# A change to a kernel

A Trainium2 kernel in raw Bass for eight cores. Each change is traced through the code before it is run; then its result is given, and at the end why.

## The inputs

From the reference program:

~~~python
kernel_name = 'mk_seq_postln_d1_jaxref_1024_ab2f21'
~~~

The reference program's inputs, by name, type and shape, before any split over the cores:

~~~text
L0_attn_x: float32 [4, 4096, 1024]
L0_attn_wq: float32 [1024, 1024]
L0_attn_wk: float32 [1024, 1024]
L0_attn_wv: float32 [1024, 1024]
L0_attn_wgq: float32 [1024, 512]
L0_attn_wgk: float32 [1024, 512]
L0_attn_wgv: float32 [1024, 512]
L0_attn_r_out_w: float32 [512, 1024]
L0_attn_gate_local_w: float32 [16, 64]
L0_attn_gate_remote_w: float32 [16, 64]
L0_attn_w_out: float32 [1024, 1024]
L0_ffn_router_w: float32 [8, 1024]
L0_ffn_router_b: float32 [8]
L0_ffn_lang_w: float32 [4, 1024]
L0_ffn_lang_b: float32 [4]
L0_ffn_w1: float32 [8, 1024, 4096]
L0_ffn_b1: float32 [8, 4096]
L0_ffn_w2: float32 [8, 4096, 1024]
L0_ffn_b2: float32 [8, 1024]
~~~

## The kernel

This version passes the check below. Parts that the changes do not touch are left out, as marked.

~~~python
from contextlib import ExitStack
import numpy as np
import ml_dtypes
import concourse.bass as bass
import concourse.mybir as mybir
from concourse.bass_utils import run_bass_kernel_spmd
F32 = mybir.dt.float32
BF16 = mybir.dt.bfloat16
I32 = mybir.dt.int32
AF = mybir.ActivationFunctionType
ALU = mybir.AluOpType
AX = mybir.AxisListType.X
BF16NP = ml_dtypes.bfloat16
D = 1024
# ... lines 15 to 51 left out
def build_program():
# ... lines 53 to 92 left out
    with es:
# ... lines 94 to 103 left out
        PS = es.enter_context(nc.psum_tensor("ps", [128, 4096], F32))
        PB = [PS[:, 512 * i:512 * i + 512] for i in range(8)]
# ... lines 106 to 115 left out
        wo_t = sba("wo_t", [128, 8192], BF16)
# ... lines 117 to 124 left out
        x1bb = sba("x1bb", [128, D], BF16)
# ... lines 126 to 128 left out
        id_f = sba("id_f", [128, 128], F32)
# ... lines 130 to 136 left out
        ln_s = sba("ln_s", [128, 8], F32)
# ... lines 138 to 165 left out
        x1_tc = [x1_t0, x1_t1]
# ... lines 167 to 171 left out
        combT = sba("combT", [128, D], BF16)
# ... lines 173 to 275 left out
        t_wo = sem("t_wo")
        t_x1t = sem("t_x1t")
        t_rt = sem("t_rt")
# ... lines 279 to 290 left out
        s_x1 = sem("s_x1")
        s_x1b = sem("s_x1b")
        s_x1t = sem("s_x1t")
# ... lines 294 to 318 left out
        v_x1t = sem("v_x1t")
        v_lg = sem("v_lg")
        v_rl = sem("v_rl")
        v_oh = sem("v_oh")
        v_pos = sem("v_pos")
# ... lines 324 to 336 left out
        def tensor_program(t):
            t.wait_ge(d_id, 32)
            def x_transposes(k, n):
# ... lines 340 to 345 left out
                for dc in range(8):
                    ins = t.transpose(bank[:, :].bitcast(BF16)[:, dc * 128:(dc + 1) * 128],
                                      xb[n % XR][:, dc * 128:(dc + 1) * 128], id_b[:, :])
                ins.then_inc(t_xt, 1)
            def pooled(i):
                j = i - 2
                t.wait_ge(d_xb[i % XR], 16 * (i // XR + 1))
                for nh in range(2):
                    ins = t.matmul(PB[6 + nh][0:64, :], poolw[:, 62 - 2 * j:126 - 2 * j],
                                   xb[i % XR][:, nh * 512:(nh + 1) * 512], start=(j == 0), stop=(j == 31))
# ... lines 356 to 360 left out
            def keys(G, first, mc, lo, n):
                bank = proj_bank(G, first)
                for kc in range(8):
                    ins = t.matmul(bank[:, 0:n], W0[:, kc * 1024 + mc * 128:kc * 1024 + mc * 128 + 128],
                                   xT[:, kc * 1280 + lo:kc * 1280 + lo + n], start=(kc == 0), stop=(kc == 7))
                ins.then_inc(t_p, 1)
            def queries(G, first, dc, lo):
                bank = proj_bank(G, first)
                for kc in range(8):
                    ins = t.matmul(bank[:, :], W1[:, kc * 1024 + dc * 128:kc * 1024 + dc * 128 + 128],
                                   xT[:, kc * 1280 + lo:kc * 1280 + lo + 512], start=(kc == 0), stop=(kc == 7))
                ins.then_inc(t_p, 1)
            def vals(G, first, pos, nh):
                bank = proj_bank(G, first)
                for kc in range(8):
                    ins = t.matmul(bank[:, :], xT[:, kc * 1280 + pos * 128:kc * 1280 + pos * 128 + 128],
                                   W0[:, kc * 1024 + nh * 512:kc * 1024 + nh * 512 + 512],
                                   start=(kc == 0), stop=(kc == 7))
                ins.then_inc(t_p, 1)
            def gates():
                for tt in range(8):
                    for kc in range(8):
                        ins = t.matmul(PB[4][:, tt * 32:(tt + 1) * 32],
                                       QT[:, kc * 1024 + tt * 128:kc * 1024 + tt * 128 + 128],
                                       Wg[:, kc * 32:(kc + 1) * 32], start=(kc == 0), stop=(kc == 7))
                ins.then_inc(t_gate, 1)
            def lat_queries(m, p, lo):
                for kc in range(8):
                    ins = t.matmul(PB[p][:, :], W1[:, kc * 512 + p * 128:kc * 512 + p * 128 + 128],
                                   xT[:, kc * 1280 + lo:kc * 1280 + lo + 512], start=(kc == 0), stop=(kc == 7))
# ... lines 391 to 393 left out
                t.wait_ge(s_gq, z + 1)
                if z >= 2:
                    t.wait_ge(s_le, z - 1)
                t.matmul(PB[4 + p % 2][:, :], GKbd[:, p * 128:(p + 1) * 128], GQT[:, p * 512:(p + 1) * 512],
                         start=True, stop=True).then_inc(t_ls, 1)
            def lat_values(m, p):
                z = 4 * m + p
                t.wait_ge(v_lm, z + 1)
                if z >= 1:
                    t.wait_ge(v_lat, z)
                t.matmul(PB[6][:, :], onesbd[:, :], eP[z % 2][:, :], start=True, stop=True)
                t.matmul(PB[7][:, :], GVbd[:, p * 128:(p + 1) * 128], eP[z % 2][:, :],
                         start=True, stop=True).then_inc(t_ll, 1)
            def lat_out(m, i):
                tc = 4 * m + i
                if i >= 2:
                    t.wait_ge(v_rem, tc - 1)
                for nh in range(2):
                    for p in range(4):
                        ins = t.matmul(PB[2 * (i % 2) + nh][:, :],
                                       latT[:, p * 512 + i * 128:p * 512 + i * 128 + 128],
                                       ro_t[:, p * 1024 + nh * 512:p * 1024 + nh * 512 + 512],
                                       start=(p == 0), stop=(p == 3))
                ins.then_inc(t_rem, 1)
            def latent(b):
                for n in range(2):
                    m = 2 * b + n
                    lo = 512 * n + (256 if b == 0 else 0)
                    if n == 1:
                        t.wait_ge(v_rem, 4 * m)
                    lat_queries(m, 0, lo)
                    lat_queries(m, 1, lo)
                    lat_scores(m, 0)
                    lat_queries(m, 2, lo)
                    lat_scores(m, 1)
                    lat_values(m, 0)
                    lat_queries(m, 3, lo)
                    lat_scores(m, 2)
                    lat_values(m, 1)
                    lat_scores(m, 3)
                    lat_values(m, 2)
                    lat_values(m, 3)
                    t.wait_ge(v_lat, 4 * m + 4)
                    for i in range(4):
                        lat_out(m, i)
            def scores(tc, h):
                u = 16 * tc + h
                if u >= 3:
                    t.wait_ge(s_ex, u - 2)
                po = 64 * (h % 2)
                for c in range(3):
                    pos = ring(tc - 2 + c)
                    ins = t.matmul(PB[u % 3][:, c * 128:(c + 1) * 128],
                                   KT[po:po + 64, (h // 2) * 1280 + pos * 128:(h // 2) * 1280 + pos * 128 + 128],
                                   QT[po:po + 64, (h // 2) * 1024 + (tc % 8) * 128:
                                      (h // 2) * 1024 + (tc % 8) * 128 + 128], start=True, stop=True)
                ins.then_inc(t_st, 1)
            def values(tc, h):
                u = 16 * tc + h
                g = 0 if h < 6 else (1 if h < 11 else 2)
                first = PVG[g][0]
                gp = 3 * tc + g
                t.wait_ge(v_mk, u + 1)
                if h == first and gp >= 2:
                    t.wait_ge(v_pvg, gp - 1)
                for c in range(3):
                    pos = ring(tc - 2 + c)
                    ins = t.matmul(PB[3 + gp % 2][:, (h - first) * 65:(h - first) * 65 + 65],
                                   Pt[u % 4][:, c * 128:(c + 1) * 128],
                                   V[:, pos * 1040 + h * 65:pos * 1040 + h * 65 + 65],
                                   start=(c == 0), stop=(c == 2))
                ins.then_inc(t_pv, 1)
            def heads_transposed(tc):
                t.wait_ge(v_pvg, 3 * tc + 3)
                if tc >= 1:
                    t.wait_ge(v_x1t, tc)
                bank = PB[5][:, :].bitcast(BF16)
                for dc in range(8):
                    ins = t.transpose(bank[:, dc * 128:(dc + 1) * 128],
# ... lines 473 to 479 stand in the diff
                if tc >= 1:
                    t.wait_ge(s_x1t, tc)
# ... lines 482 to 512 stand in the diff
                t.matmul(PB[7][:, 64:96], tri[:, 128:256], cumx[:, :], start=False,
                         stop=True).then_inc(t_pos, 1)
            def local(b):
                t.wait_ge(v_rem, 8 * b + 8)
# ... lines 517 to 532 stand in the diff
                values(8 * b + 7, 15)
            for i in range(10):
                x_transposes(i, i)
                if i >= 2:
                    pooled(i)
            G = 0
            t.wait_ge(v_xt, 10)
            t.wait_ge(d_wk, 16)
            def other_tokens(G):
                if G % 2 == 0 and G < 48:
                    pooled(10 + G // 2)
            for lo, n in ((0, 512), (512, 512), (1024, 256)):
                for mc in range(8):
                    keys(G, 0, mc, lo, n)
                    other_tokens(G)
                    G += 1
            t.wait_ge(d_wq, 16)
            for n in range(2):
                for dc in range(8):
                    queries(G, 0, dc, 256 + 512 * n)
                    other_tokens(G)
                    G += 1
            t.wait_ge(d_wv, 16)
            for pos in range(10):
                for nh in range(2):
                    vals(G, 0, pos, nh)
                    other_tokens(G)
                    G += 1
            t.wait_ge(d_wg, 16)
            t.wait_ge(v_p, NP0)
            gates()
            t.wait_ge(v_xp, 1)
            bank = PB[5][:, :].bitcast(BF16)
            for dc in range(8):
                ins = t.transpose(bank[:, dc * 64:(dc + 1) * 64], xpb[0:64, dc * 128:(dc + 1) * 128],
                                  id_b[0:64, 0:64])
            ins.then_inc(t_xp, 1)
            t.wait_ge(v_xpT, 1)
            t.wait_ge(d_wgk, 16)
            for gc in range(4):
                for kc in range(8):
                    ins = t.matmul(PB[6][:, gc * 128:(gc + 1) * 128],
                                   wgk_t[:, kc * 512 + gc * 128:kc * 512 + gc * 128 + 128],
                                   xpT2[:, kc * 128:(kc + 1) * 128], start=(kc == 0), stop=(kc == 7))
            ins.then_inc(t_gk, 1)
            t.wait_ge(d_wgv, 16)
            for kc in range(8):
                ins = t.matmul(PB[7][:, :], xpT2[:, kc * 128:(kc + 1) * 128],
                               wgv_t[:, kc * 512:(kc + 1) * 512], start=(kc == 0), stop=(kc == 7))
            ins.then_inc(t_gv, 1)
            t.wait_ge(d_wgq, 16)
            t.wait_ge(d_const, 16 * 9)
            t.wait_ge(v_gk, 1)
            t.wait_ge(v_gv, 1)
            t.wait_ge(s_gate, 1)
            t.wait_ge(d_ro, 16)
            latent(0)
            local(0)
            t.wait_ge(s_ex, 128)
            t.wait_ge(v_pvg, 24)
            for k in range(10, 18):
                x_transposes(k, k + 24)
            t.wait_ge(v_xt, 18)
            t.wait_ge(d_wk2, 16)
            def last_tiles(k):
                if k == 0:
                    x1_transposed(6)
                elif k == 1:
                    heads_transposed(7)
                elif k == 2:
                    router(6)
                elif k == 4:
                    out_proj(7)
                elif k == 11:
                    x1_transposed(7)
                elif k == 13:
                    router(7)
            for n in range(2):
                for mc in range(8):
# ... lines 612 to 615 left out
            for n in range(2):
                for dc in range(8):
                    queries(G, NP0, dc, 512 * n)
                    G += 1
            t.wait_ge(d_wv2, 16)
            for pos in range(8):
                for nh in range(2):
                    vals(G, NP0, pos, nh)
# ... lines 624 to 628 left out
            t.wait_ge(v_lg, 8)
            latent(1)
            local(1)
            x1_transposed(14)
            heads_transposed(15)
            router(14)
            out_proj(15)
            x1_transposed(15)
            router(15)
            positions(3)
            t.wait_ge(v_pos, 4)
            t.matmul(PB[7][:, 96:104], tri[:, 128:256], cumb[:, :], start=True,
                     stop=True).then_inc(t_cnt, 1)
            def transposed_tokens(s):
                for u in range(NSUB):
# ... lines 644 to 649 left out
                    for kc in range(8):
                        ins = t.transpose(bank[:, kc * 128:(kc + 1) * 128],
                                          xg[k][:, kc * 128:(kc + 1) * 128], id_b[:, :])
                    ins.then_inc(t_xT, 1)
            transposed_tokens(0)
            for g in range(NE):
                for j in range(SG):
                    s = g * SG + j
                    t.wait_ge(v_xT, NSUB * (s + 1))
                    for c in range(4):
# ... lines 660 to 662 left out
                        for q in (2 * c, 2 * c + 1):
                            if 8 * s + q >= 4:
                                t.wait_ge(s_gelu, 8 * s + q - 3)
                            for fq in range(4):
                                f8 = 4 * (q % 2) + fq
                                for kc in range(8):
                                    ins = t.matmul(PB[q % 4][:, fq * 128:(fq + 1) * 128],
                                                   w1A[:, c * 8192 + (f8 * 8 + kc) * 128:
                                                       c * 8192 + (f8 * 8 + kc) * 128 + 128],
                                                   xTs[s % 2][:, kc * BT:(kc + 1) * BT],
                                                   start=(kc == 0), stop=(kc == 7))
# ... lines 674 to 676 left out
                for j in range(SG):
                    s = g * SG + j
                    t.wait_ge(s_gelu, 8 * (s + 1))
                    for u in range(NSUB):
# ... lines 681 to 687 left out
                        for c in range(4):
# ... lines 689 to 692 left out
                            for f8 in range(8):
                                f = 8 * c + f8
                                for nh in range(2):
                                    ins = t.matmul(PB[bank + nh][:, :],
                                                   hT[j][:, f * BT + u * 128: f * BT + u * 128 + 128],
                                                   w2B[:, c * 8192 + f8 * 1024 + nh * 512:
                                                       c * 8192 + f8 * 1024 + nh * 512 + 512],
# ... lines 700 to 704 left out
        def vector_program(v):
# ... lines 706 to 724 left out
            def query_copy(G, dc, n):
                v.wait_ge(t_p, G + 1)
                v.tensor_copy(QT[:, dc * 1024 + n * 512:dc * 1024 + (n + 1) * 512],
                              PB[G % 4][:, :]).then_inc(v_p, 1)
            def value_copy(G, pos, nh):
                v.wait_ge(t_p, G + 1)
                v.tensor_copy(V[:, pos * 1040 + nh * 520:pos * 1040 + nh * 520 + 520]
# ... lines 732 to 811 left out
            def heads_copy(tc):
                v.wait_ge(t_ct, tc + 1)
                v.tensor_copy(combT[:, :], PB[5][:, :].bitcast(BF16)).then_inc(v_ct, 1)
            def residual(tc):
                v.wait_ge(t_wo, tc + 1)
                v.wait_ge(d_xre[tc % 2], 16 * (tc // 2 + 1))
                v.scalar_tensor_tensor(x1_tc[tc % 2][:, :], x1_tc[tc % 2][:, :], 1.0, PS[:, 3072:4096],
                                       ALU.mult, ALU.add, accum_out=ln_s[:, 0:1]).then_inc(v_sum, 1)
                v.wait_ge(v_sum, tc + 1)
                v.tensor_scalar(ln_s[:, 1:2], ln_s[:, 0:1], -1.0 / 1024, None, ALU.mult).then_inc(v_nm1, 1)
            def shift(tc):
                v.wait_ge(s_rsd, tc + 1)
                v.wait_ge(v_nm1, tc + 1)
                v.tensor_tensor(ln_s[:, 5:6], ln_s[:, 1:2], ln_s[:, 4:5], ALU.mult).then_inc(v_nmr1, 1)
            def x1_copy(tc):
                v.wait_ge(t_x1t, 2 * tc + 1)
                v.tensor_copy(x1Tf[:, 0:512], PB[5][:, :]).then_inc(v_x1t, 1)
            def logits(tc):
                v.wait_ge(t_rt, tc + 1)
                v.tensor_tensor(lg[:, (tc % 4) * 12:(tc % 4) * 12 + 12], PB[7][:, 0:12], lrb[:, :],
                                ALU.add).then_inc(v_lg, 1)
# ... lines 833 to 848 left out
                own += 1
                v.wait_ge(v_own, own)
                v.tensor_tensor(e8(rl)[:, :, 0:4], lp3[:, :, 0:4], lp3[:, :, 1:5], ALU.add)
                v.tensor_tensor(e8(rl)[:, :, 4:8], lp3[:, :, 0:4], lp3[:, :, 1:5], ALU.add).then_inc(v_own, 1)
                own += 1
                v.wait_ge(v_own, own)
                v.scalar_tensor_tensor(e8(rl), e8(rl), 0.1, lg3[:, :, 4:12], ALU.mult, ALU.add).then_inc(v_rl, 1)
                return own
            def best(own, dst, mx, src):
                v.reduce_max(mx[:, :], e8(src), axis=AX).then_inc(v_own, 1)
                own += 1
                v.wait_ge(v_own, own)
                v.tensor_tensor(e8(key), e8(src), over(mx[:, :], 8), ALU.is_ge).then_inc(v_own, 1)
                own += 1
                v.wait_ge(v_own, own)
                v.tensor_tensor(e8(key), e8(key), w8, ALU.mult).then_inc(v_own, 1)
                own += 1
                v.wait_ge(v_own, own)
                v.reduce_max(s4[:, :], e8(key), axis=AX).then_inc(v_own, 1)
                own += 1
                v.wait_ge(v_own, own)
                v.tensor_tensor(e8(dst), e8(key), over(s4[:, :], 8), ALU.is_ge).then_inc(v_own, 1)
                own += 1
                v.wait_ge(v_own, own)
                return own
            def choices(own, b):
                v.wait_ge(s_e8, b + 1)
                v.reduce_sum(s4[:, :], e8(p8), axis=AX).then_inc(v_own, 1)
                own += 1
                v.wait_ge(v_own, own)
                v.reciprocal(r4[:, :], s4[:, :]).then_inc(v_own, 1)
                own += 1
                v.wait_ge(v_own, own)
                v.tensor_tensor(e8(p8), e8(p8), over(r4[:, :], 8), ALU.mult).then_inc(v_own, 1)
                own += 1
                v.wait_ge(v_own, own)
                own = best(own, oh1, m1, p8)
                v.scalar_tensor_tensor(rl[:, :], oh1[:, :], -2.0, p8[:, :], ALU.mult, ALU.add).then_inc(v_own, 1)
                own += 1
                v.wait_ge(v_own, own)
                own = best(own, oh2, m2, rl)
                v.tensor_tensor(ohb[:, :], oh1[:, :], oh2[:, :], ALU.add)
                v.tensor_copy(cumx[:, 0:8], cumb[:, :])
                v.tensor_tensor(s4[:, :], m1[:, :], m2[:, :], ALU.add).then_inc(v_own, 1)
                own += 1
                v.wait_ge(v_own, own)
                v.reciprocal(r4[:, :], s4[:, :]).then_inc(v_own, 1)
                own += 1
                for k in range(3):
                    v.wait_ge(v_own, own)
                    v.tensor_tensor(cumx[:, 8 * k + 8:8 * k + 16], cumx[:, 8 * k:8 * k + 8],
                                    ohb[:, 8 * k:8 * k + 8], ALU.add).then_inc(v_own, 1)
                    own += 1
                v.wait_ge(v_own, own)
                v.tensor_tensor(cumb[:, :], cumx[:, 24:32], ohb[:, 24:32], ALU.add).then_inc(v_oh, 1)
                pw3 = pw[:, 8 * b:8 * b + 8].rearrange("p (t k) -> p t k", k=2)
                v.tensor_tensor(pw3[:, :, 0], m1[:, :], r4[:, :], ALU.mult)
                v.tensor_tensor(pw3[:, :, 1], m2[:, :], r4[:, :], ALU.mult).then_inc(v_own, 1)
                own += 1
                v.wait_ge(v_own, own)
                return own
            def places(own, b):
                v.wait_ge(t_pos, b + 1)
                v.tensor_tensor(e8(posx), PB[7][:, 64:96].rearrange("p (t c) -> p t c", c=8),
                                cst[:, C_E2048:C_E2048 + 8].unsqueeze(1).to_broadcast((128, 4, 8)),
                                ALU.add).then_inc(v_pos, 1)
                v.wait_ge(v_pos, b + 1)
                vv3 = vv[:, 8 * b:8 * b + 8].rearrange("p (t k) -> p t k", k=2)
                v.tensor_tensor(key[:, :], posx[:, :], oh1[:, :], ALU.mult)
                v.tensor_tensor(rl[:, :], posx[:, :], oh2[:, :], ALU.mult).then_inc(v_own, 1)
                own += 1
                v.wait_ge(v_own, own)
                v.reduce_sum(vv3[:, :, 0], e8(key), axis=AX)
                v.reduce_sum(vv3[:, :, 1], e8(rl), axis=AX).then_inc(v_own, 1)
                own += 1
                v.wait_ge(v_own, own)
                v.tensor_copy(vi[:, 8 * b:8 * b + 8], vv[:, 8 * b:8 * b + 8]).then_inc(v_vi, 1)
                return own
            def local(own, b):
# ... lines 928 to 946 stand in the diff
                    if h == 7:
                        own = heads(own, tc, 0)
                    elif h == 12:
                        own = heads(own, tc, 1)
                    elif h == 1 and tc % 8 >= 1:
                        own = heads(own, tc - 1, 2)
                return heads(own, 8 * b + 7, 2)
            for k in range(10):
                x_copy(k)
            G = 0
            for lo, n in ((0, 512), (512, 512), (1024, 256)):
                for mc in range(8):
                    key_copy(G, mc, lo, n)
                    G += 1
            for n in range(2):
                for dc in range(8):
                    query_copy(G, dc, n)
                    G += 1
            for pos in range(10):
                for nh in range(2):
                    value_copy(G, pos, nh)
                    G += 1
            v.wait_ge(d_const, 16 * 9)
            v.wait_ge(t_pool, 32)
            v.tensor_copy(xpb[0:64, :], PS[0:64, 3072:4096]).then_inc(v_xp, 1)
            own = gate_values(own, 0)
            v.wait_ge(t_xp, 1)
            xp3 = PB[5][:, :].bitcast(BF16)[:, 0:512].rearrange("p (k c) -> p k c", c=64)
            xpT3 = xpT2[:, :].rearrange("p (k c) -> p k c", c=128)
            v.tensor_copy(xpT3[:, :, 0:64], xp3)
            v.tensor_copy(xpT3[:, :, 64:128], xp3).then_inc(v_xpT, 1)
            for bank, dst, done, out in ((PB[6], GKbd, t_gk, v_gk), (PB[7], GVbd, t_gv, v_gv)):
                v.wait_ge(done, 1)
                for r in (0, 64):
                    ins = v.tensor_copy(dst[r:r + 64, :].rearrange("p (g c) -> p g c", c=128)[:, :, r:r + 64],
                                        bank[r:r + 64, :].rearrange("p (g c) -> p g c", c=128)[:, :, r:r + 64])
                ins.then_inc(out, 1)
            own = latent(own, 0)
            own = local(own, 0)
            for k in range(10, 18):
                x_copy(k)
            for n in range(2):
                for mc in range(8):
                    key_copy(G, mc, 512 * n, 512)
                    k = G - NP0
                    G += 1
                    if k == 1:
                        x1_copy(6)
                    elif k == 2:
                        heads_copy(7)
                    elif k == 3:
                        logits(6)
                    elif k == 6:
                        residual(7)
                    elif k == 8:
                        shift(7)
                    elif k == 12:
                        x1_copy(7)
                    elif k == 14:
                        logits(7)
            for n in range(2):
                for dc in range(8):
                    query_copy(G, dc, n)
                    G += 1
            for pos in range(8):
                for nh in range(2):
                    value_copy(G, pos, nh)
                    G += 1
            own = gate_values(own, 1)
            own = latent(own, 1)
            own = local(own, 1)
            x1_copy(14)
            heads_copy(15)
            logits(14)
            residual(15)
            shift(15)
            x1_copy(15)
            logits(15)
            own = languages(own, 3)
            own = choices(own, 3)
            own = places(own, 3)
# ... lines 1028 to 1276 left out
                v.wait_ge(v_own, own)
                v.scalar_tensor_tensor(ce8, r8, float(CAP) - 0.5, ce8, ALU.is_ge, ALU.mult).then_inc(v_own, 1)
                own += 1
                v.wait_ge(v_own, own)
                v.tensor_tensor(yi[:, lo:lo + 8], v8, ce8, ALU.add).then_inc(v_yi, 1)
                v.wait_ge(v_yi, lo // 8 + 1)
                return own
            v.tensor_scalar(frb[:, :], fr[:, :], float(BT), None, ALU.mult).then_inc(v_own, 1)
            own += 1
            for g in range(NE):
                for j in range(SG):
                    s = g * SG + j
                    v.wait_ge(d_b1, 16 * SG * (g + 1))
                    for q in range(8):
                        v.wait_ge(t_h, 8 * s + q + 1)
                        v.tensor_tensor(PB[q % 4][:, :].rearrange("p (f c) -> p f c", c=BT),
                                        PB[q % 4][:, :].rearrange("p (f c) -> p f c", c=BT),
                                        b1s[j][:, 4 * q:4 * q + 4].unsqueeze(2).to_broadcast((128, 4, BT)),
                                        ALU.add).then_inc(v_hb, 1)
                        if q == 3 and j + 1 < SG:
                            token_copy(s + 1)
                for k in range(NUNIT):
                    i = g * NUNIT + k
                    s = g * SG + k // NSUB
                    if k == NUNIT - 1 and g + 1 < NE:
                        token_copy(s + 1)
                    v.wait_ge(t_s2, 4 * i + 4)
                    v.wait_ge(d_b2, 16 * (s + 1))
                    if i >= 2:
                        v.wait_ge(d_y[i % 2], 16 * (i // 2))
                    for nh in range(2):
                        v.tensor_tensor(yst[i % 2][:, nh * 512:(nh + 1) * 512], PB[4 + 2 * (k % 2) + nh][:, :],
                                        b2s[:, nh * 512:(nh + 1) * 512], ALU.add).then_inc(v_y, 1)
                    if g == 0 and k < 4:
                        own = answer_rows(own, 8 * k)
            for i in range(NT):
                xr = w1A[:, :].bitcast(F32)[:, i * 1024:(i + 1) * 1024]
                g1 = w2B[:, :].bitcast(F32)[:, (i % 8) * 2048:(i % 8) * 2048 + 1024]
                g2 = w2B[:, :].bitcast(F32)[:, (i % 8) * 2048 + 1024:(i % 8) * 2048 + 2048]
                o = 8 * (i % 4)
                v.wait_ge(d_xr, 64)
                v.wait_ge(d_g[i % 8], 32 * (i // 8 + 1))
                v.scalar_tensor_tensor(xr, g1, pw[:, 2 * i:2 * i + 1], xr, ALU.mult, ALU.add).then_inc(v_own, 1)
                own += 1
                v.wait_ge(v_own, own)
                v.scalar_tensor_tensor(xr, g2, pw[:, 2 * i + 1:2 * i + 2], xr, ALU.mult, ALU.add,
                                       accum_out=st2[:, o:o + 1]).then_inc(v_t, 1)
                v.wait_ge(v_t, i + 1)
                v.tensor_scalar(st2[:, o + 1:o + 2], st2[:, o:o + 1], -1.0 / 1024, None, ALU.mult).then_inc(v_nm, 1)
                v.wait_ge(s_rsd2, i + 1)
                v.wait_ge(v_nm, i + 1)
                v.tensor_tensor(st2[:, o + 5:o + 6], st2[:, o + 1:o + 2], st2[:, o + 4:o + 5],
                                ALU.mult).then_inc(v_nmr, 1)
        def scalar_program(s):
            s.wait_ge(v_init, 7)
            def gate_exp(b):
                s.wait_ge(t_gate, b + 1)
                if b >= 1:
                    s.wait_ge(v_gate, b)
                s.activation(gexp[:, :], PB[4][:, 0:256], AF.Exp, scale=-1.0).then_inc(s_gate, 1)
            def lat_query_copy(m, p):
                z = 4 * m + p
                s.wait_ge(t_gq, z + 1)
                if z >= 4:
                    s.wait_ge(t_ls, z - 3)
                s.activation(GQT[:, p * 512:(p + 1) * 512], PB[p][:, :], AF.Identity).then_inc(s_gq, 1)
            def lat_exp(m, p):
                z = 4 * m + p
                s.wait_ge(t_ls, z + 1)
                if z >= 2:
                    s.wait_ge(t_ll, z - 1)
                s.activation(eP[z % 2][:, :], PB[4 + p % 2][:, :], AF.Exp, scale=0.125).then_inc(s_le, 1)
            def latent(b):
                for m in (2 * b, 2 * b + 1):
                    lat_query_copy(m, 0)
                    lat_query_copy(m, 1)
                    lat_exp(m, 0)
                    lat_query_copy(m, 2)
                    lat_exp(m, 1)
# ... lines 1356 to 1377 stand in the diff
            def lang_exp(b):
                s.wait_ge(v_lg, 4 * b + 4)
                s.activation(lp[:, :].rearrange("p (t c) -> p t c", c=5)[:, :, 0:4],
                             lg[:, :].rearrange("p (t c) -> p t c", c=12)[:, :, 0:4], AF.Exp).then_inc(s_e4, 1)
            def router_exp(b):
                s.wait_ge(v_rl, b + 1)
                s.activation(p8[:, :], rl[:, :], AF.Exp).then_inc(s_e8, 1)
            def local(b):
                for u in range(128 * b, 128 * b + 128):
                    tc, h = u // 16, u % 16
                    s.wait_ge(t_st, u + 1)
# ... lines 1389 to 1417 stand in the diff
            for sl in range(NSLOT):
                j = sl % SG
                if sl >= SG:
                    s.wait_ge(t_s2, 4 * NSUB * (sl - SG + 1))
                for q in range(8):
                    s.wait_ge(v_hb, 8 * sl + q + 1)
                    s.activation(hT[j][:, q * 4 * BT:(q + 1) * 4 * BT], PB[q % 4][:, :],
                                 AF.Gelu).then_inc(s_gelu, 1)
            for i in range(NT):
                xr = w1A[:, :].bitcast(F32)[:, i * 1024:(i + 1) * 1024]
                o = 8 * (i % 4)
                s.wait_ge(v_nm, i + 1)
                s.activation(hT[0][:, 0:1024], xr, AF.Square, bias=st2[:, o + 1:o + 2],
                             accum_out=st2[:, o + 2:o + 3]).then_inc(s_sq2, 1)
                s.wait_ge(s_sq2, i + 1)
                s.activation(st2[:, o + 3:o + 4], st2[:, o + 2:o + 3], AF.Ln, scale=1.0 / 1024,
                             bias=eps_c[:, :]).then_inc(s_ln2, 1)
                s.wait_ge(s_ln2, i + 1)
                s.activation(st2[:, o + 4:o + 5], st2[:, o + 3:o + 4], AF.Exp, scale=-0.5).then_inc(s_rsd2, 1)
                s.wait_ge(v_nmr, i + 1)
                s.activation(xr, xr, AF.Identity, scale=st2[:, o + 4:o + 5],
                             bias=st2[:, o + 5:o + 6]).then_inc(s_out, 1)
        def gpsimd_program(g):
            bc_list = g.to_reg(NE * 2048 - 1)
            bc_tok = g.to_reg(2047)
            bc_b1 = g.to_reg(NE * 128 - 1)
            bc_b2 = g.to_reg(NE - 1)
            bc_w = g.to_reg(NE * 512 - 1)
            bc_p = [g.to_reg(max(gr, 1) * 512 - 1) for gr in range(NE)]
            bc_wf = g.to_reg(NE * 2048 - 1)
            bc_y = g.to_reg(NSLOT * BT - 1)
            def x_load(n):
                i = n if n < 34 else n - 24
                if n in (8, 9):
                    g.wait_ge(t_xt, n - 7)
                elif n >= 10:
                    g.wait_ge(t_pool, n - 9)
                g.dma_start(xb[n % XR][:, :], x_comb[i, :, :]).then_inc(d_xb[n % XR], 16)
            def cast(i):
                e, c, k = i // 16, (i // 4) % 4, i % 4
                r = (4 * e + c) * 128
                if i >= 2:
                    g.wait_ge(d_cast[i % 2], 16 * (i // 2))
                g.dma_start(w1s[r:r + 128, :].rearrange("p (a b) -> (p a) b", b=2048)[128 * k:128 * k + 128, :],
                            w1_in[e, c, :, :].rearrange("p (a b) -> (p a) b", b=2048)[128 * k:128 * k + 128, :]
                            ).then_inc(d_cast[i % 2], 16)
            for n in range(4):
                x_load(n)
            g.dma_start(W0[:, :], wk_in).then_inc(d_wk, 16)
            for n in range(4, 10):
                x_load(n)
            g.dma_start(W1[:, :], wq_in).then_inc(d_wq, 16)
            g.dma_start(Wg[:, :], wg_in).then_inc(d_wg, 16)
            for n in range(10, 18):
                x_load(n)
            g.dma_start(wgk_t[:, :], wgk_in).then_inc(d_wgk, 16)
            g.dma_start(wgv_t[:, :], wgv_in).then_inc(d_wgv, 16)
            g.dma_start(ro_t[:, :], ro_in).then_inc(d_ro, 16)
            for n in range(18, 30):
                x_load(n)
            g.wait_ge(t_p, 24)
            g.wait_ge(d_wks, 16)
            g.dma_start(W0[:, :], wv_in).then_inc(d_wv, 16)
            for n in range(30, 34):
                x_load(n)
            g.wait_ge(t_p, 40)
            g.wait_ge(d_wqs, 16)
            g.dma_start(W1[:, 0:4096], wgq_in).then_inc(d_wgq, 16)
            g.dma_start(wo_t[:, :], wo_in).then_inc(d_wo, 16)
            for n in range(34, 42):
                x_load(n)
            def scatter(b, i):
                g.wait_ge(v_vi, b + 1)
                for n in range(8 * b, 8 * b + 8):
                    if n >= 1:
                        g.wait_ge(d_ids, 16 * n)
                    g.indirect_dma_start(idtab, bass.IndirectOffsetOnAxis(ap=vi[:, n:n + 1], axis=0),
                                         tokid[:, (n // 2) * 16:(n // 2) * 16 + 16], None,
                                         bounds_check=bc_list, oob_is_err=False).then_inc(d_ids, 16)
# ... lines 1497 to 1619 left out
        def sync_program(y):
            y.dma_start(id_b[:, :], identb_in).then_inc(d_id, 16)
            y.dma_start(poolw[:, :], poolw_in).then_inc(d_id, 16)
            y.dma_start(id_f[:, :], ident_in).then_inc(d_const, 16)
# ... lines 1624 to 1634 left out
            y.dma_start(x1_tc[0][:, :], x_comb[2, :, :]).then_inc(d_xre[0], 16)
# ... lines 1636 to 1648 left out
            y.dma_start(x1_tc[1][:, :], x_comb[3, :, :]).then_inc(d_xre[1], 16)
# ... lines 1650 to 1653 left out
            for tc in range(NT):
# ... lines 1655 to 1659 left out
                y.wait_ge(s_x1, tc + 1)
                y.dma_start(x1s[tc, :, :], x1_tc[tc % 2][:, :]).then_inc(d_x1, 16)
                y.wait_ge(s_x1b, tc + 1)
                y.dma_start(x1b[tc * 128:(tc + 1) * 128, :], x1bb[:, :]).then_inc(d_x1b, 16)
                if tc + 2 < NT:
                    y.wait_ge(t_x1t, 2 * tc + 2)
                    y.wait_ge(d_x1, 16 * (tc + 1))
                    y.dma_start(x1_tc[tc % 2][:, :], x_comb[4 + tc, :, :]).then_inc(d_xre[tc % 2], 16)
# ... lines 1668 to 1718 left out
def _build_mask(half):
# ... lines 1720 to 1722 left out
    if half == 0:
# ... lines 1724 to 1727 left out
def _build_latmask(half):
    n_rel = np.arange(128)[:, None] % 64
    s_glob = half * 2048 + np.arange(2048)[None, :]
    n_g = np.where(n_rel < 32, half * 32 + n_rel, (1 - half) * 32 + (n_rel - 32))
    return (n_g <= s_glob // 64).astype(BF16NP)
def kernel(L0_attn_x, L0_attn_wq, L0_attn_wk, L0_attn_wv, L0_attn_wgq, L0_attn_wgk,
# ... lines 1734 to 1782 left out
    for c in range(8):
        b, half = c // 2, c % 2
        own = x[b, half * 2048:(half + 1) * 2048]
        halo = (x[b, 2048 - 256:2048] if half == 1 else np.zeros((256, D), np.float32))
        other = x[b, (1 - half) * 2048:(2 - half) * 2048]
# ... lines 1788 to 1791 left out
        m["latmask"] = latmasks[half]
        m["mask"] = masks[half]
# ... lines 1794 to 1797 left out
    for c in range(8):
        b, half = c // 2, c % 2
        out[b, half * 2048:(half + 1) * 2048] = res.results[c]["out"]
    return out
~~~

## The check

Each version is built for the chip and then run in the instruction-level simulator with its race detector on. The run must end, and the outputs must be finite and agree with the reference within bounds. A version can fail by a data race, a semaphore race, a deadlock, NaN or inf, wrong values, a read of memory that it has not written, or a refusal by the build. The simulator fills memory that was never written with NaN and refuses most reads of bytes that still belong to an earlier tile.

## Change 1, to the kernel above

~~~diff
--- before.py
+++ after.py
@@ -473,7 +473,7 @@
                                       comb[:, (tc % 8) * 1024 + dc * 128:(tc % 8) * 1024 + dc * 128 + 128],
                                       id_b[:, :])
                 ins.then_inc(t_ct, 1)
-            def out_proj(tc):
+            def out_ready(tc):
                 t.wait_ge(v_ct, tc + 1)
                 if tc == 0:
                     t.wait_ge(d_wo, 16)
@@ -482,31 +482,45 @@
                     t.wait_ge(v_nm1, tc)
                     if tc >= 2:
                         t.wait_ge(v_lg, tc if tc % 8 == 7 else tc - 1)
-                for nh in range(2):
-                    for kc in range(8):
-                        ins = t.matmul(PB[6 + nh][:, :], combT[:, kc * 128:(kc + 1) * 128],
-                                       wo_t[:, kc * 1024 + nh * 512:kc * 1024 + nh * 512 + 512],
-                                       start=(kc == 0), stop=(kc == 7))
-                ins.then_inc(t_wo, 1)
-            def x1_transposed(tc):
+            def out_proj(tc):
+                out_ready(tc)
+                for k in range(4):
+                    out_quarter(k)
+            def out_quarter(k):
+                nh = k // 2
+                for kc in range(4 * (k % 2), 4 * (k % 2) + 4):
+                    ins = t.matmul(PB[6 + nh][:, :], combT[:, kc * 128:(kc + 1) * 128],
+                                   wo_t[:, kc * 1024 + nh * 512:kc * 1024 + nh * 512 + 512],
+                                   start=(kc == 0), stop=(kc == 7))
+                if k == 3:
+                    ins.then_inc(t_wo, 1)
+            def x1_half(tc, half):
                 t.wait_ge(s_x1, tc + 1)
                 t.wait_ge(v_ct, tc + 1)
                 t.wait_ge(v_nm1, tc + 1)
-                for half in range(2):
-                    for d4 in range(4):
-                        dc = 4 * half + d4
-                        ins = t.transpose(PB[5 + half][:, d4 * 128:(d4 + 1) * 128],
-                                          x1_tc[tc % 2][:, dc * 128:(dc + 1) * 128], id_f[:, :])
-                    ins.then_inc(t_x1t, 1)
-            def router(tc):
-                t.wait_ge(v_x1t, tc + 1)
-                t.wait_ge(s_x1t, tc + 1)
-                if tc in (4, 8, 12):
-                    t.wait_ge(v_pos, tc // 4)
-                for kc in range(8):
+                for d4 in range(4):
+                    dc = 4 * half + d4
+                    ins = t.transpose(PB[5 + half][:, d4 * 128:(d4 + 1) * 128],
+                                      x1_tc[tc % 2][:, dc * 128:(dc + 1) * 128], id_f[:, :])
+                ins.then_inc(t_x1t, 1)
+            def x1_transposed(tc):
+                x1_half(tc, 0)
+                x1_half(tc, 1)
+            def router_half(tc, half):
+                if half == 0:
+                    t.wait_ge(v_x1t, tc + 1)
+                    if tc in (4, 8, 12):
+                        t.wait_ge(v_pos, tc // 4)
+                else:
+                    t.wait_ge(s_x1t, tc + 1)
+                for kc in range(4 * half, 4 * half + 4):
                     ins = t.matmul(PB[7][:, 0:12], x1Tf[:, kc * 128:(kc + 1) * 128],
                                    lrw[:, kc * 12:(kc + 1) * 12], start=(kc == 0), stop=(kc == 7))
-                ins.then_inc(t_rt, 1)
+                if half == 1:
+                    ins.then_inc(t_rt, 1)
+            def router(tc):
+                router_half(tc, 0)
+                router_half(tc, 1)
             def positions(b):
                 t.wait_ge(v_oh, b + 1)
                 t.matmul(PB[7][:, 64:96], tri[:, 0:128], ohb[:, :], start=True, stop=False)
@@ -517,16 +531,18 @@
                 for u in range(128 * b, 128 * b + 128):
                     tc, h = u // 16, u % 16
                     scores(tc, h)
-                    if h == 0 and tc % 8 >= 2:
-                        x1_transposed(tc - 2)
-                    if h == 1 and tc in (6, 10, 14):
+                    if h in (1, 2) and tc % 8 >= 2:
+                        x1_half(tc - 2, h - 1)
+                    if h == 0 and tc in (6, 10, 14):
                         positions((tc - 6) // 4)
-                    if h == 3 and tc % 8 >= 2:
-                        router(tc - 2)
-                    if h == 4 and tc % 8 >= 1:
+                    if h in (4, 5) and tc % 8 >= 2:
+                        router_half(tc - 2, h - 4)
+                    if h == 3 and tc % 8 >= 1:
                         heads_transposed(tc - 1)
-                    if h == 7 and tc % 8 >= 1:
-                        out_proj(tc - 1)
+                    if 7 <= h <= 10 and tc % 8 >= 1:
+                        if h == 7:
+                            out_ready(tc - 1)
+                        out_quarter(h - 7)
                     if u >= 128 * b + 2:
                         values((u - 2) // 16, (u - 2) % 16)
                 values(8 * b + 7, 14)
@@ -928,19 +944,19 @@
                 for u in range(128 * b, 128 * b + 128):
                     tc, h = u // 16, u % 16
                     mask(tc, h)
-                    if h == 1 and tc % 8 >= 2:
+                    if h == 1 and tc in (6, 10, 14):
+                        own = places(own, (tc - 6) // 4)
+                    if h == 2 and tc % 8 >= 2:
                         x1_copy(tc - 2)
-                    if h == 2 and tc in (6, 10, 14):
-                        own = places(own, (tc - 6) // 4)
-                    if h == 4 and tc % 8 >= 2:
+                    if h == 6 and tc % 8 >= 2:
                         logits(tc - 2)
-                    if h == 5 and tc % 8 >= 1:
+                    if h == 4 and tc % 8 >= 1:
                         heads_copy(tc - 1)
-                    if h == 9 and tc % 8 >= 1:
+                    if h == 11 and tc % 8 >= 1:
                         residual(tc - 1)
                     if h == 10 and tc in (5, 9, 13):
                         own = languages(own, (tc - 5) // 4)
-                    if h == 12 and tc % 8 >= 1:
+                    if h == 14 and tc % 8 >= 1:
                         shift(tc - 1)
                     if h == 14 and tc in (5, 9, 13):
                         own = choices(own, (tc - 5) // 4)
@@ -1356,22 +1372,24 @@
                     lat_query_copy(m, 3)
                     lat_exp(m, 2)
                     lat_exp(m, 3)
-            def norm(tc):
+            def squares(tc):
                 s.wait_ge(v_nm1, tc + 1)
                 s.activation(combT[:, :], x1_tc[tc % 2][:, :], AF.Square, bias=ln_s[:, 1:2],
                              accum_out=ln_s[:, 2:3]).then_inc(s_sq, 1)
+            def deviation(tc):
                 s.wait_ge(s_sq, tc + 1)
                 s.activation(ln_s[:, 3:4], ln_s[:, 2:3], AF.Ln, scale=1.0 / 1024, bias=eps_c[:, :]).then_inc(s_ln, 1)
                 s.wait_ge(s_ln, tc + 1)
                 s.activation(ln_s[:, 4:5], ln_s[:, 3:4], AF.Exp, scale=-0.5).then_inc(s_rsd, 1)
             def normed(tc):
                 s.wait_ge(v_nmr1, tc + 1)
+                s.activation(x1_tc[tc % 2][:, :], x1_tc[tc % 2][:, :], AF.Identity, scale=ln_s[:, 4:5],
+                             bias=ln_s[:, 5:6]).then_inc(s_x1, 1)
+            def bf16_rows(tc):
+                s.wait_ge(s_x1, tc + 1)
                 if tc >= 1:
                     s.wait_ge(d_x1b, 16 * tc)
-                s.activation(x1bb[:, :], x1_tc[tc % 2][:, :], AF.Identity, scale=ln_s[:, 4:5],
-                             bias=ln_s[:, 5:6]).then_inc(s_x1b, 1)
-                s.activation(x1_tc[tc % 2][:, :], x1_tc[tc % 2][:, :], AF.Identity, scale=ln_s[:, 4:5],
-                             bias=ln_s[:, 5:6]).then_inc(s_x1, 1)
+                s.activation(x1bb[:, :], x1_tc[tc % 2][:, :], AF.Identity).then_inc(s_x1b, 1)
             def x1_copy(tc):
                 s.wait_ge(t_x1t, 2 * tc + 2)
                 s.activation(x1Tf[:, 512:1024], PB[6][:, :], AF.Identity).then_inc(s_x1t, 1)
@@ -1389,29 +1407,39 @@
                     if u >= 4:
                         s.wait_ge(t_pv, u - 3)
                     s.activation(Pt[u % 4][:, :], PB[u % 3][:, 0:384], AF.Exp, scale=0.125).then_inc(s_ex, 1)
-                    if h == 1 and tc % 8 >= 2:
+                    if h == 0 and tc % 8 >= 2:
+                        bf16_rows(tc - 2)
+                    if h == 3 and tc % 8 >= 2:
                         x1_copy(tc - 2)
-                    if h == 8 and tc in (5, 9, 13):
+                    if h == 9 and tc in (5, 9, 13):
                         lang_exp((tc - 5) // 4)
-                    if h == 10 and tc % 8 >= 1:
-                        norm(tc - 1)
-                    if h == 12 and tc in (5, 9, 13):
+                    if h == 11 and tc in (5, 9, 13):
                         router_exp((tc - 5) // 4)
+                    if h == 12 and tc % 8 >= 1:
+                        squares(tc - 1)
                     if h == 13 and tc % 8 >= 1:
+                        deviation(tc - 1)
+                    if h == 15 and tc % 8 >= 1:
                         normed(tc - 1)
             gate_exp(0)
             latent(0)
             local(0)
+            bf16_rows(6)
             x1_copy(6)
-            norm(7)
+            squares(7)
+            deviation(7)
             normed(7)
+            bf16_rows(7)
             x1_copy(7)
             gate_exp(1)
             latent(1)
             local(1)
+            bf16_rows(14)
             x1_copy(14)
-            norm(15)
+            squares(15)
+            deviation(15)
             normed(15)
+            bf16_rows(15)
             x1_copy(15)
             lang_exp(3)
             router_exp(3)
~~~

### Trace

1. The diff, hunk by hunk.
 - Tensor: `out_proj` becomes `out_ready` plus four `out_quarter` (banks 6, 7; `t_wo`). `x1_transposed` becomes two `x1_half` (banks 5, 6; `t_x1t`). `router` becomes two `router_half` (PB[7] columns 0:12; `t_rt`).
 - Tensor `local`: x1 halves at h=1,2; `positions` at 0; router halves at 4,5; `heads_transposed` at 3; quarters at 7..10.
 - Vector `local`: places 1, x1_copy 2, heads_copy 4, logits 6, residual 11, shift 14.
 - Scalar: `norm` splits into `squares` and `deviation`; `normed` writes x1_tc only; `bf16_rows` reads the normalised x1_tc into x1bb.
 - Scalar `local`: bf16_rows 0, x1_copy 3, lang_exp 9, router_exp 11, squares 12, deviation 13, normed 15; the tails follow.

2. Value of `bf16_rows`. x1_tc is already normalised after `normed`, and `s.wait_ge(s_x1, tc + 1)` precedes a plain Identity, so x1bb receives the same rows. `d_x1b >= 16*tc` still guards x1bb reuse.

3. Who overwrites x1_tc while `bf16_rows` reads it? Previously s_x1b was raised before s_x1. Sync does: wait s_x1, store x1s; `y.wait_ge(s_x1b, tc + 1)`, store x1bb; then wait `t_x1t >= 2*tc+2` and d_x1, and reload x1_tc. The reload is issued on the same sync queue after the s_x1b wait, so `bf16_rows(tc)` has finished. The store of x1s and `bf16_rows` are two reads. This closes.

4. Bank 6 across out_proj, x1 halves and copies. For tile j=tc-1 in iteration tc: quarters of j at h=7..10 write banks 6 and 7. `out_ready(j)` waits v_ct j+1, s_x1t >= j, v_nm1 >= j, v_lg >= j-1 (j when j%8==7). x1_half(j-1,1) at h=2 of iteration tc writes PB[6]; its reader is Scalar `x1_copy(j-1)` at h=3, raising s_x1t to j. Quarter j overwrites after s_x1t >= j. This closes.
 Bank 6 written by x1_half(j,1) in the next iteration: it waits `v_nm1 >= j+1`, which follows residual j. This closes.

5. Bank 7: the router for j-1 writes PB[7][:,0:12] at h=4,5 of iteration tc, and logits(j-1) reads at h=6, v_lg=j. `out_ready(j)` at h=7 waits only v_lg >= j-1 for tc=j+1. Does out_quarter(2), writing bank 7 at h=9, race with logits(j-1)? Check the order before the change: router(tc-2) at h=3, then out_proj(tc-1) at h=7, so the numbering matters. In iteration tc the router is for tile tc-2=j-1; its logits raise v_lg to j. The wait `v_lg >= tc-1` with tc=j gives j-1, that is logits(j-2). The bare wait does not cover logits(j-1).
 Indirect cover: Vector is in-order. Between router_half(j-1,1) (Tensor, h=5 of iteration tc) and out_quarter(2) at h=9 stand `values` calls with `v_mk >= u'+1`. At h=7, after the quarter, values for h=5 runs; at h=8, values for h=6, needing v_mk of the mask at h=6; at h=9 the quarter precedes values for h=7. Vector runs `mask(tc,6)` then logits(j-1), since h=6 places logits after the mask. Before quarter 2 at h=9, Tensor has waited for v_mk through h=6 only. That does not cover logits(j-1).
 Other Tensor waits: scores(tc,9) waits `s_ex >= u-2`, i.e. exp of h=6 done. values h=6 is `first` of g=1, and waits `v_pvg >= gp-1`, gp=3tc+1, so v_pvg >= 3tc, heads of the previous tile group 2, at Vector h=1. None covers logits.

6. The same question for the old code: was logits(tc-2) at h=4 covered? Quarter nh=1 came at h=7 immediately, after values of h=4 (run at h=6), so v_mk through mask(tc,4) was waited; logits at h=4 came after mask(4). That left logits uncovered by v_mk, yet the old kernel passes. Its other wait there is `v_ct >= j+1`: heads_copy(tc-1) was at Vector h=5, after logits(tc-2) at h=4. So v_ct supplied the order.

7. In the new code heads_copy(tc-1) is at Vector h=4, before logits(tc-2) at h=6. `out_ready(j)` waits v_ct >= j+1, met after heads_copy(j), which now precedes logits(j-1). The cover is gone.
 Concretely, tc=3, j=2: router_half(1,1) at h=5 raises t_rt to 2; Vector logits(1) waits t_rt >= 2 after mask(3,6), and reads PB[7][:,0:12]. Tensor at h=7: v_ct >= 3 (met at Vector h=4), s_x1t >= 2, v_nm1 >= 2, v_lg >= 1 (logits(0)). Quarter 2 at h=9 then writes the whole of PB[7] with start=True. The last Vector knowledge is v_mk for u=16*3+6, from mask(3,6), which immediately precedes logits(1).

8. Could another engine carry the order? scores(3,9) waits s_ex of h=6. Scalar exp of u=(3,6) waits `t_st` and `t_pv`, which give nothing from Vector past the masks. Scalar x1_copy(1) at h=3 waits Tensor only. At h=8, values h=6 waits `v_mk >= 55` and v_pvg >= 9; heads(2,2) at Vector h=1. The heads at Vector h=7 come after logits, but no Tensor wait before quarter 2 asks for them: values h=11 would want v_pvg >= 3tc+1. So nothing orders logits(1)'s read of bank 7 before quarter 2's write.
 `mask` itself is among the left-out lines; v_mk counting u+1 per mask is what the Tensor wait shows.

9. Is the tc%8==7 tile safe? There v_lg >= tc, and out_proj(7) runs in `last_tiles` with logits(6) covered. Only iterations tc with tc%8 >= 2 suffer: j=1..6 and 9..14. For j=1, tc=2, `if tc >= 2` is false, so there is no v_lg wait at all, and logits(0) at h=6 of tile 2 is uncovered too.

10. Remaining places. combT: `squares(j)` writes it after v_nm1, so the projection has been read; heads_copy(j+1) waits t_ct, and Tensor heads_transposed waits v_x1t >= tc. At h=3 it comes after x1_half(j-1,0), whose s_x1 implies squares finished. Bank 5: x1_half(0) at h=1 writes, Vector x1_copy at h=2 raises v_x1t to tc-1 before heads_transposed(tc-1) at h=3. bank 5 closes.
 positions at h=0 for tc=6: PB[7][:,64:96], waits v_oh; places at h=1 reads. Residual(tc-2) read bank 7 before v_oh, since choices follows it. The next router waits v_pos. closes.
 router_half(half=0) starts on bank 7 after v_x1t, after residual(tc-2). closes.
 Deadlock: residual at Vector h=11 needs t_wo, raised at Tensor h=10 before values of h=8; Vector before h=11 needs masks through 11, hence exp of 11 and scores(11). scores(11) follows quarter 3 on Tensor with no Vector need. Scalar squares at 12 needs v_nm1 after mask 11. No cycle appears.

11. Weighing. Every wait before quarter 2 leaves logits unordered, twelve times per run. The Trainium skill's PSUM page says Tensor writing and Vector reading one bank and quadrant must be separated by a semaphore; the timing slack of two heads is no order. A detector that works from semaphores should report a race on PB[7], before any value check. The forecast is a data race.

Verdict before the run: it fails with a data race (chance of passing: 8 in 100).

### Result

The version failed with a data race.

~~~text
PsumBankConflict: PSUM bank conflict (core 0): PE WRITE(ps) and the earlier DVE READ(ps) both use PSUM bank 7, partitions 0-31, and nothing orders them: the earlier instruction is DVE instruction #188 and engine PE is only synchronized with DVE instructions through #187.
Prior Instruction I-19373 : DVE TensorTensor out=[dt.float32@lg_set:[[48, 128], [1, 12]]] in=[dt.float32@ps_set+3584:[[4096, 128], [1, 12]], dt.float32@lrb_s_set:[[12, 128], [1, 12]]] op=AluOpType.add  update:S[v_lg]++1
Current Instruction I-1493 :  PE Matmult out=[dt.float32@ps_set+3584:[[4096, 128], [1, 512]]] in=[dt.bfloat16@wo_t_set+512:[[8192, 128], [1, 512]], dt.bfloat16@combT_set:[[1024, 128], [1, 128]]] start_tensor_calc=True stop_tensor_calc=False tile_size=(128, 128) tile_position=(0, 0) 
~~~

## Trying a fix

Steps 5, 7 and 9 found it. DVE #188 writes `lg` at offset 0, so it is a `logits` with `tc % 4 == 0`, fitting step 9's `logits(0)`; PE, synchronized through #187, writes `ps_set+3584` from `wo_t_set+512`, `out_quarter(2)`'s first matmul. A repair needs `v_lg >= tc` in `out_ready`, from tile 1.

~~~diff
--- before.py
+++ after.py
@@ -481,6 +481,5 @@
                     t.wait_ge(s_x1t, tc)
                     t.wait_ge(v_nm1, tc)
-                    if tc >= 2:
-                        t.wait_ge(v_lg, tc if tc % 8 == 7 else tc - 1)
+                    t.wait_ge(v_lg, tc)
             def out_proj(tc):
                 out_ready(tc)
~~~

`logits(tc - 1)` raises `v_lg` to `tc`, so every projection from tile 1 now follows the read of bank 7. The new risk is a deadlock. In `local`, Tensor waits at h=7, while Vector needs only the masks through h=6 and `t_rt` from h=5, both already fed by Tensor. Tiles 7 and 15 keep their count, and tile 8's count of 8 is met before `latent(1)`. A hidden fault in left-out lines remains possible but looks unlikely. Chance of passing: 92 in 100.

The patched version passed the check.

The run confirms the cause, and the passing check shows no second fault; the patched version was not run on a chip. The patch cures the fault. It also holds `out_quarter(0)` and `out_quarter(1)`, which write only bank 6, where a wait before `out_quarter(2)` would do. The forecast's "Vector needs only the masks through h=6 and `t_rt` from h=5" is false: `x1_copy` and `heads_copy` wait for `t_x1t` and `t_ct`, also raised before h=7.

## Why change 1 failed

The rule, from the message and the Trainium skill's PSUM page, is that Tensor and Vector accesses to one bank and quadrant need a semaphore between them. Before the change, `heads_copy` followed logits on the in-order Vector queue, so the wait for `v_ct` protected the read. The page says the hardware does not arbitrate, so an overlap on a chip would also do harm; not run there.

The trace in hindsight. The trace's forecast was right, by the right cause. Steps 5 to 7 decided it: step 6 found that `v_ct` had protected the old kernel, and step 7 that the move removes this.

Step 8 says "The heads at Vector h=7 come after logits, but no Tensor wait before quarter 2 asks for them", which holds: quarter 2 precedes values for h=7, and `v_pvg` of 3tc is met at h=1. Step 9's list, j=1 to 6 and 9 to 14, and step 11's twelve recount correctly.

The result settles the doubt over indirect cover. Step 8 rested `mask` on left-out lines; the message agrees with a cover that ends just before logits. The absence of a deadlock in step 10 is supported by the patched version, which keeps that schedule and only adds a wait for `v_lg` at tile 1 and raises the count at later tiles outside 7 and 15.

Step 10 has two slips that leave its conclusions standing. For `heads_copy(j+1)` against `squares(j)` the covering half is `x1_half(j, 0)`; `x1_half(j-1, 0)` waits only for `s_x1 >= j`, which implies no more than `squares(j-1)`. Tensor also does not reach scores(11) from quarter 3 "with no Vector need": values for h=8 stands between them and waits for `v_mk` of the mask at h=8, which Vector runs before residual, so there is still no cycle.

To carry over. When a change reorders reads on an in-order engine, check each wait on a neighbouring instruction's semaphore that silently covered the moved read, and recount whether the buffer's own semaphore names the latest reader.
